# A change to a kernel

A Trainium2 kernel in raw Bass. Each change is traced through the code before it is run; then its result is given, and at the end why.

## The inputs

From the reference program:

~~~python
kernel_name = 'mk_decoder_preln_d1_seqx_r4_2c1977'
~~~

The reference program's inputs, by name, type and shape:

~~~text
x: float32 [4, 1024, 256]
ctx_1024: float32 [4, 64, 256]
mask_Bx1x1xS2_ik0: int32 [4, 1, 1, 64]
mask_1x1xSxS2_ik0: int32 [1, 1, 1024, 64]
L0_attn_q_proj_w: float32 [256, 256]
L0_attn_k_proj_w: float32 [256, 256]
L0_attn_v_proj_w: float32 [256, 256]
L0_attn_b_proj_w: float32 [4, 256]
L0_attn_q_conv_w: float32 [256, 4]
L0_attn_k_conv_w: float32 [256, 4]
L0_attn_v_conv_w: float32 [256, 4]
L0_attn_fir_short_w: float32 [4, 64, 3]
L0_attn_fir_long_w: float32 [4, 64, 31]
L0_attn_fg_w1: float32 [256, 448]
L0_attn_fg_b1: float32 [256]
L0_attn_fg_w2: float32 [4, 256]
L0_attn_fg_b2: float32 [4]
L0_attn_logit_temp: float32 [1]
L0_attn_o_norm_w: float32 [64]
L0_attn_o_proj_w: float32 [256, 256]
L0_xattn_Wq: float32 [256, 256]
L0_xattn_bq: float32 [256]
L0_xattn_Wk: float32 [256, 256]
L0_xattn_bk: float32 [256]
L0_xattn_Wv: float32 [256, 256]
L0_xattn_bv: float32 [256]
L0_ffn_gate_w: float32 [8, 256]
L0_ffn_lb_bias: float32 [8]
L0_ffn_expert_gate_w: float32 [8, 128, 256]
L0_ffn_expert_up_w: float32 [8, 128, 256]
L0_ffn_expert_down_w: float32 [8, 256, 128]
L0_ffn_shared_gate_w: float32 [256, 256]
L0_ffn_shared_up_w: float32 [256, 256]
L0_ffn_shared_down_w: float32 [256, 256]
~~~

## The kernel

This version passes the check below. Parts that the changes do not touch are left out, as marked.

~~~python
from contextlib import ExitStack
from itertools import cycle
import numpy as np
import concourse.bass as bass
from concourse import mybir
ALU = mybir.AluOpType
ACT = mybir.ActivationFunctionType
AX = mybir.AxisListType
F32 = mybir.dt.float32
BF16 = mybir.dt.bfloat16
I32 = mybir.dt.int32
P = 128
B, L, D = 4, 1024, 256
G = 2
GT = L // G
T = GT // P
NG = B * G
H, DH = 4, 64
HT = T * H
CK = D // P
CONV, FS, FL = 4, 3, 31
XH, XD, S2 = 16, 16, 64
NPAIR = XH // 2
E, EI = 8, 128
ES = 10
NEG = -1.0e9
MIN_LOCAL = 0.05
LEVELS = (1, 2, 4, 8, 16, 32, 64)
QB = 32
NQ = P // QB
HALF = QB // 2
# ... lines 32 to 45 stand in the diff
SLOTS = 256 * P
AHEAD = 6
assert E * max(REGION) + E - 1 <= 256
def columns(spec):
    at, out = 0, {}
    for name, width in spec:
        out[name] = (at, at + width)
        at += width
    return out, at
CONST, NCONST = columns([("ident", P), ("lower", P), ("upper", P)] + [(f"level{s}", P) for s in LEVELS]
                        + [("eye64", DH), ("headsel", 2), ("mean_s", P), ("mean_l", P), ("ones", P),
                           ("head16", 8), ("eye32", 32), ("before", E * E), ("past", 32)])
PARAM, NPARAM = columns([("conv", 6 * CONV), ("fir_s", CK * FS), ("fir_l", CK * FL), ("fg_b1", CK),
                         ("bq", CK), ("bk", CK), ("bv", D), ("fg_b2", 4), ("lb", E), ("temp", 1), ("onorm", 1)])
WEIGHT, NWEIGHT = columns([("k", CK * D), ("q", CK * D), ("v", CK * D), ("beta", CK * H), ("fg1", 4 * D),
                           ("fg2", CK * 4), ("o", CK * D), ("route", CK * E), ("xq", CK * D), ("xk", CK * D),
                           ("xv", CK * D)])
PER_GROUP = {
    "hs_stats_ready": 1, "hs_rstd_ready": 1, "hs_rows_ready": 1, "hs_stored": 16, "halo_ready": 1,
    "first_tap": 6, "conv_ready": 6, "act_ready": 6, "squares_ready": 4, "rnorm_ready": 1,
    "v_stored": 16, "v_spread": 2,
    "v_loaded": 16, "hs_loaded": 16, "long_loaded": 16,
    "gram_ready": 16, "diag_ready": 16, "units_ready": 1, "solved": 1, "diag_cleared": 4, "rows_ready": 8,
    "compact_ready": 1, "blocks_ready": 1, "short_done": 2, "delta_ready": 4, "exp_ready": 1, "gate_ready": 2,
    "mix_ready": 2, "osq_ready": 2, "oms_ready": 2, "orms_ready": 2, "on_ready": 1,
    "x_stats_ready": 2, "x_rstd_ready": 2, "x_rows_ready": 2, "mask_ready": 1, "top_ready": 8, "x2_ready": 1,
    "rows_added": 1, "scores_ready": 1, "prefix_ready": 1, "slots_ready": 1,
}
PER_BATCH = {"ctx_loaded": 48, "kblk_ready": 1, "kq0_stored": 16, "kq1_stored": 16, "kq0_loaded": 16,
             "kq1_loaded": 16, "long0_stored": 16, "long1_stored": 16, "long2_stored": 16, "long3_stored": 16}
def decoder(nc, x, ctxT, pad_row, pad_col, sub, subT, const_d, param_d, weight_d, ffn_d, out, x2_d, xnT_d):
    es = ExitStack()
    with es:
# ... lines 79 to 81 left out
        def sem(name):
            if name not in sems:
                sems[name] = es.enter_context(nc.semaphore(name))
            return sems[name]
# ... lines 86 to 93 left out
        slots_x = [nc.dram_tensor(f"slots_x{h}", (SLOTS, D), F32, kind="Internal").ap() for h in range(PARTS)]
        slots_y = [nc.dram_tensor(f"slots_y{h}", (NTILE[h] * P, D), F32, kind="Internal").ap() for h in range(PARTS)]
# ... lines 96 to 118 left out
        stats, mv, rstd = ([sb(f"{n}_{i}", [P, T] + w) for i in ("hs", "x")]
# ... lines 120 to 152 left out
        def region():
            at = [0]
            def take(*dims):
# ... lines 156 to 158 left out
                assert at[0] <= ARENA, at[0]
# ... lines 160 to 216 left out
        shift = take(PARTS, E)
        count = take(PARTS, E)
# ... lines 219 to 222 left out
        region_at = take(PARTS, E)
# ... lines 224 to 228 left out
        words = [take(NWORD3 + NWORD8).bitcast(I32) for _ in range(PARTS)]
        pad_f = take(E)
        pad_at = [take(E).bitcast(I32) for _ in range(PARTS)]
# ... lines 232 to 238 left out
        fg = [take(GT) for _ in range(2)]
        fh = [take(GT) for _ in range(2)]
        take(2 * CK * GT)
        routed = take(E, 3 * D)
        xin = take(8, D)
# ... lines 244 to 261 left out
        S = wt[:, T * 2 * P:T * 2 * P + 4 * P].rearrange("p (s i c) -> p s i c", s=2, i=2)
        assert T * 2 * P + 4 * P <= WEIGHT["beta"][0]
        def window(M, at, width=P):
# ... lines 265 to 297 left out
            def link(self, ins):
                self.after(self.step(ins))
# ... lines 300 to 325 left out
        def _(pe):
# ... lines 327 to 714 left out
            def tile_experts(h):
                pe.wait_ge(sem("tiles_ready"), h + 1)
                for k in range((NTILE[h] + 7) // 8):
                    w_ = pe.value_load(words[h][0:1, NWORD3 + k:NWORD3 + k + 1], min_val=0, max_val=8 ** 8 - 1)
                    for j in range(8):
                        if 8 * k + j < NTILE[h]:
                            tile_w[TILE0[h] + 8 * k + j] = (w_ >> (3 * j)) & 7
            gate_up = routed.rearrange("p e (s c n) -> p e s c n", s=3, c=CK)
            flat = routed.rearrange("p e n -> p (e n)")
            def rows_turned(n):
                o = open_bank(pe, f"xT.{n}", 0)
                pe.wait_ge(sem(f"xin{n % 8}_loaded"), 16 * (n // 8 + 1))
                for c in range(CK):
                    last = tr(o[:, c * P:(c + 1) * P], xin[:, n % 8, c * P:(c + 1) * P], ident)
                full(last, f"xT.{n}")
            def gate_and_up(n):
                o = open_bank(pe, f"gu.{n}", 1 + n % 2)
                drained(pe, f"xT.{n}")
                for c in range(CK):
                    last = mm(o[:, 0:2 * EI].rearrange("p (s n) -> p s n", s=2), xTs[:, n % 2, c, :],
                              gate_up[:, bass.ds(tile_w[n], 1), 0:2, c, :].rearrange("p e s n -> p (e s) n"),
                              start=c == 0, stop=c == CK - 1)
                full(last, f"gu.{n}")
            def hidden_turned(n):
                o = open_bank(pe, f"hT.{n}", 3)
                drained(pe, f"gu.{n}")
                full(tr(o[:, 0:P], hm[:, n % 2, :], ident), f"hT.{n}")
            def down(n):
                o = open_bank(pe, f"y.{n}", 7)
                drained(pe, f"hT.{n}")
# ... lines 745 to 757 stand in the diff
            at_step = [-2]
            def steps(k):
                for _ in range(k):
                    tile_step(at_step[0])
                    at_step[0] += 1
            context, rows, queries, masked_scores, turned_scores, values, turned, routing = cross(NG - 1)
            positions(NG - 2)
            pe.wait_ge(ffn_loaded, 16 * E)
            tile_experts(0)
            steps(5)
            rows()
            steps(1)
            queries()
            steps(1)
            for t in range(T):
                masked_scores(t)
                steps(2)
                turned_scores(t)
                steps(1)
                values(t)
                steps(1)
            steps(4)
            turned()
            routing()
            steps(2)
            late_in(NG - 1, (None, None))
            steps(2)
            late_out(NG - 1, (None, None))
            positions(NG - 1)
            steps(8)
            n = "weights.0"
            o = open_bank(pe, n, next(cross_bank))
# ... lines 790 to 796 stand in the diff
            act.wait_ge(setup_pool, N_POOL_SETUP)
            act.wait_ge(setup_dve, 1)
            act.activation(rtemp[:, 1:2], rtemp[:, 0:1], ACT.Exp, scale=-1.0).then_inc(sem("temp_exp"), 1)
            act.wait_ge(sem("temp_exp"), 1)
            act.activation(rtemp[:, 2:3], rtemp[:, 1:2], ACT.Ln, bias=cst("ones")[:, 0:1]).then_inc(sem("temp_ln"), 1)
            def evac(out_, in_, name, func=ACT.Copy, **kw):
                free(act.activation(out_, in_, func, **kw), name)
            def hidden_rows(i):
                for c in range(CK):
                    n = f"hsT{c}.{i}"
                    o = filled(act, n)
                    if c == 0 and i:
                        act.wait_ge(sem("hs_stored"), 16 * i)
                        act.wait_ge(sem("beta_done"), i)
                    evac(hsT[:, c, :], o[:, :], n)
            def project(i, j):
                n = f"proj{j}.{i}"
                o = filled(act, n)
                act.wait_ge(sem("halo_ready"), i + 1)
                ins = act.activation(pre[:, j, CONV - 1:], o[:, :], ACT.Copy)
                free(ins, n)
                drained(act, n)
                k = 6 * i + j
                if k >= 4:
                    act.wait_ge(sem("act_ready"), k - 3)
                at = PARAM["conv"][0] + j * CONV
                done(act.activation(cv[:, k % 4, :], pre[:, j, 0:GT], ACT.Copy, scale=param[:, at:at + 1]),
                     "first_tap")
            def silu(i, j):
# ... lines 826 to 967 left out
                for k in range(2):
                    act.wait_ge(sem("mix_ready"), 2 * i + k + 1)
                    done(act.activation(osq[:, 2 * k:2 * k + 2, :], om[:, 2 * k:2 * k + 2, :], ACT.Square), "osq_ready")
                for c in range(CK):
                    n = f"oT{c}.{i}"
                    o = filled(act, n)
                    evac(h1T[:, c, :], o[:, :], n)
                if ahead:
                    front_blocks(i + 1)
            for t in range(T):
                front_values(0, t)
                long_filter(0, t)
            for k in range(4, 8):
                long_filter(0, k)
            for k in range(8):
                long_filter(1, k)
            act.wait_ge(phase, N_PHASE)
            act.wait_ge(setup_main, N_MAIN_SETUP)
            front_blocks(0)
            for i in range(NG):
                body(i, cross(i - 1) if i else None, i + 1 < NG)
            def rows_turned(n):
                o = filled(act, f"xT.{n}")
                if n >= 2:
                    filled(act, f"gu.{n - 2}")
                evac(xTs[:, n % 2, :, :], o[:, 0:D].rearrange("p (c t) -> p c t", c=CK), f"xT.{n}")
            def gate(n):
                o = filled(act, f"gu.{n}")
                if n >= 2:
# ... lines 997 to 1005 stand in the diff
                for _ in range(k):
                    tile_step(at_step[0])
                    at_step[0] += 1
            rows, probs, routing, router, late = cross(NG - 1)
            steps(5)
            rows()
            steps(1 + 1)
            for t in range(T):
                steps(2)
                probs(t)
                steps(2)
            steps(4)
            routing()
            router()
# ... lines 1020 to 1026 stand in the diff
            def once(ins):
                n_setup[0] += 1
                ins.then_inc(setup_pool, 1)
                pool.wait_ge(setup_pool, n_setup[0])
            once(pool.memset(minus_half[:, :], -0.5))
            once(pool.memset(eps[:, 0, :], 1e-5))
            once(pool.memset(eps[:, 1, :], 1e-12))
            once(pool.memset(ext, 0.0))
            once(pool.memset(zeros[:, :, :], 0.0))
            once(pool.memset(pre[:, :, 0:CONV - 1], 0.0))
            once(pool.memset(vS[:, :, :, :, 0:1], 0.0))
            once(pool.memset(vT[:, :, 0:FS - 1], 0.0))
            once(pool.memset(Va[:, :, :], 0.0))
            once(pool.memset(Va[0:64, :, 32:33], 1.0))
            once(pool.memset(Va[64:128, :, 33:34], 1.0))
            assert n_setup[0] == N_POOL_SETUP
            pool.wait_ge(tables_loaded, 16 * N_TABLES)
            own = Steps(pool, "pool_step")
            def norm_scale(i, tag, k):
                pool.wait_ge(sem(f"{tag}_stats_ready"), k)
                own.link(pool.tensor_tensor(rstd[i][:, :], mv[i][:, :, 1], eps[:, 0, 0:T], ALU.add))
                done(pool.tensor_tensor(rstd[i][:, :], rstd[i][:, :], minus_half[:, 0:T], ALU.pow),
                     f"{tag}_rstd_ready")
            def rnorm(i):
                drained(pool, f"stat.{i}")
                own.link(pool.tensor_tensor(rn[:, i, :, :], st[:, i, :, 0:8],
                                            eps[:, 1, 0:8].unsqueeze(1).broadcast_to([P, T, 8]), ALU.add))
                done(pool.tensor_tensor(rn[:, i, :, :], rn[:, i, :, :],
                                        minus_half[:, 0:8].unsqueeze(1).broadcast_to([P, T, 8]), ALU.pow),
# ... lines 1056 to 1071 left out
            def tile_tables():
# ... lines 1073 to 1077 left out
                for h in range(PARTS):
# ... lines 1079 to 1086 left out
            def scatter(i):
                pool.wait_ge(sem("slots_ready"), i + 1)
                for t in range(T):
                    for k in range(2):
                        pool.indirect_dma_start(
                            slots_x[PART[i]][:, :],
                            bass.IndirectOffsetOnAxis(ap=slot_at[:, i * T + t, k:k + 1], axis=0),
                            xn_f[:, t, :], None).then_inc(sem(f"scattered{PART[i]}"), 16)
            def pads(h):
                pool.wait_ge(sem("tiles_ready"), h + 1)
                for e in range(E):
                    pool.indirect_dma_start(
                        slots_x[h][:, :], bass.IndirectOffsetOnAxis(ap=pad_at[h][:, e:e + 1], axis=0),
                        const[:, 0:D], None).then_inc(sem(f"padded{h}"), 16)
# ... lines 1101 to 1127 left out
                    for r in range(NQ):
                        rr = slice(QB * r, QB * r + QB)
                        done(pool.tensor_copy(diag[rr, :, hh], A[rr, hh, rr].rearrange("p h j -> p j h")),
                             "diag_ready")
                        pool.wait_ge(sem("diag_ready"), HT * i + H * t + r + 1)
            def front_cleared(i):
                for r in range(NQ):
                    rr = slice(QB * r, QB * r + QB)
                    done(pool.memset(A[rr, :, rr], 0.0), "diag_cleared")
                    pool.wait_ge(sem("diag_cleared"), 4 * i + r + 1)
            def front_steps(i, x=None):
                pool.wait_ge(sem("units_ready"), i + 1)
                for k in range(QB - 1, 0, -1):
                    m0 = k // 2
                    nm = HALF - m0
                    tmp = rank1[:, 0:nm * k].rearrange("p (m j) -> p m j", m=nm)
                    own.link(pool.tensor_tensor(tmp, rows32[:, m0:, k].unsqueeze(2).broadcast_to([P, nm, k]),
                                                units[:, 0:k, k].unsqueeze(1).broadcast_to([P, nm, k]), ALU.mult))
                    ins = pool.tensor_tensor(rows32[:, m0:, 0:k], rows32[:, m0:, 0:k], tmp, ALU.subtract)
                    if k > 1:
                        own.link(ins)
                    else:
                        done(ins, "solved")
                    if k == 15 and x is not None:
                        norm_scale(1, "x", 2 * x + 2)
            def body(i, x, ahead):
                if x is not None:
                    norm_scale(1, "x", 2 * x + 1)
                if i == 0:
# ... lines 1157 to 1164 stand in the diff
                        h = PART[i - 2]
                        pool.wait_ge(sem(f"scattered{h}"), 32 * T * (i - 1 - FIRST[h]))
                    front_solve(i + 1)
                    front_steps(i + 1, x)
                elif x is not None:
                    norm_scale(1, "x", 2 * x + 2)
                for k in range(2):
                    pool.wait_ge(sem("oms_ready"), 2 * i + k + 1)
                    hh = slice(k * HT // 2, (k + 1) * HT // 2)
                    done(pool.tensor_tensor(orn[:, hh], oss[:, hh], minus_half[:, hh], ALU.pow), "orms_ready")
                if ahead:
                    front_cleared(i + 1)
            front_rows(0)
            front_solve(0)
            pool.sem_inc(sem("first_rows_set"), 1)
            front_cleared(0)
            pool.wait_ge(phase, N_PHASE)
            for i in range(NG):
                body(i, i - 1 if i else None, i + 1 < NG)
            norm_scale(1, "x", 2 * NG - 1)
            scatter(NG - 2)
            norm_scale(1, "x", 2 * NG)
            scatter(NG - 1)
            pads(PARTS - 1)
            def gather(i):
                h = PART[i]
                if i == FIRST[h]:
                    pool.wait_ge(sem("results_placed"), h + 1)
                    for k in range(T):
                        pool.wait_ge(sem(f"ys{k}_stored"), 16 * len(range(k, TILE0[h + 1], T)))
                for t in range(T):
                    if i >= 2:
                        pool.wait_ge(sem("gathered_used"), (i - 2) * T + t + 1)
                    for k in range(2):
                        pool.indirect_dma_start(
                            gathered[:, i % 2, t, k, :], None, slots_y[h][:, :],
                            bass.IndirectOffsetOnAxis(ap=result_at[:, i * T + t, k:k + 1], axis=0))\
# ... lines 1202 to 1205 left out
        def _(dve):
# ... lines 1207 to 1266 left out
            def weights_scaled():
# ... lines 1268 to 1273 left out
                assert n_setup[0] == N_DVE_SETUP, n_setup
# ... lines 1275 to 1326 left out
                dve.wait_ge(sem("diag_ready"), HT * (i + 1))
# ... lines 1328 to 1351 left out
            def cross(i):
# ... lines 1353 to 1396 left out
                def scores(t):
                    for c in range(CK):
# ... lines 1399 to 1402 left out
                        done(V.tensor_reduce(mine, ov, AX.X, ALU.max), "top_ready")
# ... lines 1404 to 1426 left out
                def rows3():
                    if i:
                        h = PART[i - 1]
                        dve.wait_ge(sem(f"scattered{h}"), 32 * T * (i - FIRST[h]))
# ... lines 1431 to 1454 left out
            def ranks(i):
# ... lines 1456 to 1463 left out
                link(V.tensor_tensor(flat, flat, cst("before").unsqueeze(1).broadcast_to([P, T, E * E]), ALU.mult))
                link(V.tensor_tensor(above, above, equal, ALU.add))
                link(V.tensor_reduce(rank[:, i * T:(i + 1) * T, :], above, AX.X, ALU.add))
                step(V.tensor_scalar(sel, rank[:, i * T:(i + 1) * T, :], 2.0, None, ALU.is_lt))
                if i != FIRST[PART[i]]:
# ... lines 1469 to 1477 left out
            def slots(i):
                n = f"pos.{i}"
                o = filled(dve, n)
                ins = V.tensor_tensor(slot, o[:, 0:T * E].rearrange("p (t e) -> p t e", t=T),
                                      region_at[:, PART[i], :].unsqueeze(1).broadcast_to([P, T, E]), ALU.add)
                if i + 1 == FIRST[PART[i] + 1]:
                    step(ins)
                    ins = V.tensor_copy(count[:, PART[i], :], o[:, T * E:T * E + E])
# ... lines 1486 to 1492 left out
                link(V.tensor_reduce(mine.rearrange("p t k -> p k t"), picked, AX.X, ALU.add))
                done(V.tensor_copy(slot_at[:, i * T:(i + 1) * T, :], mine), "slots_ready")
            def tiles(h):
                NL, NJ = T * LEN[h], 8 * NWORD8
                cnt = count[:, h, :]
                full_tiles = scratch[:, 0:E * NL].rearrange("p (e l) -> p e l", e=E)
                link(V.tensor_tensor(full_tiles, cnt.unsqueeze(2).broadcast_to([P, E, NL]),
                                     level[:, 0:NL].unsqueeze(1).broadcast_to([P, E, NL]), ALU.is_gt))
                link(V.tensor_reduce(n_tiles, full_tiles, AX.X, ALU.add))
                earlier = scratch[:, 0:E * E].rearrange("p (e f) -> p e f", e=E)
                link(V.tensor_tensor(earlier, cst("before").rearrange("p (e f) -> p e f", e=E),
                                     n_tiles.unsqueeze(1).broadcast_to([P, E, E]), ALU.mult))
                link(V.tensor_reduce(ends[:, 0, :], earlier, AX.X, ALU.add))
                link(V.tensor_tensor(ends[:, 1, :], ends[:, 0, :], n_tiles, ALU.add))
                link(V.tensor_scalar(shift[:, h, :], ends[:, 0, :], float(P), -1.0, ALU.mult, ALU.add))
                past = scratch[:, 0:NJ * E].rearrange("p (j e) -> p j e", e=E)
                link(V.tensor_tensor(shift[:, h, :], shift[:, h, :], region_at[:, h, :], ALU.subtract))
                step(V.tensor_scalar(ends[:, 0, :], n_tiles, -1.0, float(REGION[h]), ALU.mult, ALU.add))
                link(V.tensor_tensor(past, tile_no.unsqueeze(2).broadcast_to([P, NJ, E]),
                                     ends[:, 1, :].unsqueeze(1).broadcast_to([P, NJ, E]), ALU.is_ge))
                link(V.tensor_reduce(tile_of[:, 0, :], past, AX.X, ALU.add))
                step(V.scalar_tensor_tensor(tile_of[:, 1, :], tile_of[:, 0, :], float(E - 1), tile_pow8,
                                            ALU.min, ALU.mult))
                link(V.tensor_tensor(past, past, ends[:, 0, :].unsqueeze(1).broadcast_to([P, NJ, E]), ALU.mult))
                link(V.tensor_reduce(tile_of[:, 2, :], past, AX.X, ALU.add))
                link(V.tensor_tensor(tile_of[:, 3, :], tile_of[:, 2, :], tile_no, ALU.add))
                link(V.tensor_tensor(tile_of[:, 3, 0:3 * NWORD3], tile_of[:, 3, 0:3 * NWORD3], tile_pow3, ALU.mult))
                step(V.tensor_reduce(words_f[:, 0:NWORD3], tile_of[:, 3, 0:3 * NWORD3].rearrange("p (w k) -> p w k", k=3),
                                     AX.X, ALU.add))
                step(V.tensor_reduce(words_f[:, NWORD3:], tile_of[:, 1, :].rearrange("p (w k) -> p w k", k=8),
                                     AX.X, ALU.add))
                link(V.scalar_tensor_tensor(pad_f, region_at[:, h, :], row_no[:, 0:1], cnt, ALU.add, ALU.add))
                step(V.tensor_copy(words[h], words_f))
                link(V.tensor_copy(pad_at[h], pad_f))
                dve.sem_inc(sem("tiles_ready"), 1)
            def results_at(h):
                tt = slice(FIRST[h] * T, FIRST[h + 1] * T)
                n_ = LEN[h] * T
                mine = scratch.rearrange("p (k t e) -> p k t e", k=2, e=E)[:, :, 0:n_, :]
                for k in range(2):
                    last = step(V.scalar_tensor_tensor(mine[:, k, :, :], rank[:, tt, :], float(k),
                                                       shift[:, h, :].unsqueeze(1).broadcast_to([P, n_, E]),
                                                       ALU.is_equal, ALU.mult))
                after(last)
                own_ = slot_f[:, tt, :].rearrange("p t k -> p k t")
                both = picked.rearrange("p k t e -> p k (t e)")[:, :, 0:n_]
                link(V.tensor_reduce(both, mine, AX.X, ALU.add))
                link(V.tensor_tensor(own_, own_, both, ALU.add))
                link(V.tensor_copy(result_at[:, tt, :], slot_f[:, tt, :]))
                dve.sem_inc(sem("results_placed"), 1)
            def body(i, x, ahead):
# ... lines 1544 to 1571 left out
                    for t in range(T):
                        n = f"solve{t}{q}.{i}"
                        o = filled(dve, n)
                        drained(dve, f"solve{t}0.{i}")
                        tt = slice(t * H, (t + 1) * H)
                        free(V.tensor_tensor(UW[:, tt, :], Y[:, tt, :], o[:, :].rearrange("p (h c) -> p h c", h=H),
                                             ALU.subtract), n)
                solve(1)
                if x:
                    queries()
                solve(2)
                if x:
                    scores(0)
                solve(3)
                if x:
                    scores(1)
                for t in range(T):
                    n = f"wa{t}.{i}"
                    o = filled(dve, n)
                    V.tensor_tensor(kqi[:, :, 1, t * P:(t + 1) * P], kqi[:, :, 1, t * P:(t + 1) * P],
                                    o[:, 0:256].rearrange("p (i c) -> p i c", i=2), ALU.subtract)
                    for r in range(2):
                        rr = slice(DH * r, DH * r + DH)
                        last = V.tensor_tensor(MT[rr, t, :, rr],
                                               cst("eye64", rr).unsqueeze(1).broadcast_to([DH, 2, DH]),
                                               o[rr, 256:384].rearrange("p (i c) -> p i c", i=2), ALU.subtract)
                    free(last, n)
                    if x and t == 2:
                        values(0)
# ... lines 1601 to 1609 stand in the diff
                    free(V.tensor_tensor(delta[:, t, :].rearrange("p (h c) -> p h c", h=H),
                                         o[:, 0:D].rearrange("p (h c) -> p h c", h=H),
                                         rn[:, i, t, 0:4].unsqueeze(2).broadcast_to([P, H, DH]), ALU.mult), n)
                    drained(dve, n)
                    done(V.tensor_reduce(dm[:, t, :], delta[:, t, :].rearrange("p (h c) -> p c h", h=H),
                                         AX.X, ALU.add), "delta_ready")
                for t in range(T):
                    if ahead and t < 2:
                        front_gram(i + 1, 2 * t)
                        front_gram(i + 1, 2 * t + 1)
                    if x and t == 2:
                        values(2)
                    outputs(t)
                    if x and t == 1:
                        scores(3)
                if ahead:
                    front_units(i + 1)
                if x:
                    values(3)
                    row_stats()
                    rows3()
                n = f"logit.{i}"
                o = filled(dve, n)
                free(V.tensor_tensor(gw[:, 2, :, :], o[:, 0:T * 4].rearrange("p (t k) -> p t k", t=T),
                                     prm("fg_b2").unsqueeze(1).broadcast_to([P, T, 4]), ALU.add), n)
                drained(dve, n)
                link(V.tensor_scalar(gw[:, 3, :, :], gw[:, 2, :, :], rtemp[:, 5:6], None, ALU.mult))
                link(V.tensor_reduce(gs[:, 0, :], gw[:, 3, :, :], AX.X, ALU.max))
                done(V.tensor_tensor(gw[:, 0, :, :], gw[:, 3, :, :],
                                     gs[:, 0, :].unsqueeze(2).broadcast_to([P, T, 4]), ALU.subtract), "gate_ready")
                dve.wait_ge(sem("exp_ready"), i + 1)
                link(V.tensor_reduce(gs[:, 1, :], gw[:, 1, :, :], AX.X, ALU.add))
# ... lines 1642 to 1648 left out
                link(V.tensor_reduce(gs[:, 1, :], gw[:, 5, :, :], AX.X, ALU.add))
# ... lines 1650 to 1675 left out
                for k in range(2):
                    dve.wait_ge(sem("osq_ready"), 2 * i + k + 1)
                    sums = gw[:, 7, 2 * k:2 * k + 2, :].rearrange("p a b -> p (a b)")
                    link(V.tensor_reduce(sums, osq[:, 2 * k:2 * k + 2, :].rearrange("p t (h c) -> p (t h) c", h=H),
                                         AX.X, ALU.add))
# ... lines 1681 to 1706 left out
            front_units(0)
            first_solve()
            long_turned(1)
            dve.wait_ge(sem("long_ready"), CK * NG)
            dve.sem_inc(phase, 1)
            dve.wait_ge(phase, N_PHASE)
            for ins in (V.memset(Tf, 0.0), V.memset(MT, 0.0), V.memset(S, 0.0)):
                ins.then_inc(setup_main, 1)
            dve.wait_ge(setup_main, N_MAIN_SETUP)
            front_compact(0)
            for i in range(NG):
                body(i, cross(i - 1) if i else None, i + 1 < NG)
            (masks, rows2, anykey, queries, context, scores, values, row_stats, rows3, routing, late,
             late_added) = cross(NG - 1)
            NT_ = NG * T
            def product(n):
                o = filled(dve, f"gu.{n}")
                dve.wait_ge(sem("tile_gate"), n + 1)
                if n >= 2:
                    filled(dve, f"hT.{n - 2}")
                free(V.tensor_tensor(hm[:, n % 2, :], o[:, EI:2 * EI], hg[:, n % 2, :], ALU.mult), f"gu.{n}")
            def hidden_turned(n):
                o = filled(dve, f"hT.{n}")
                if n >= 2:
                    filled(dve, f"y.{n - 2}")
                free(V.tensor_copy(hT[:, n % 2, :], o[:, 0:P]), f"hT.{n}")
            def result(n):
                o = filled(dve, f"y.{n}")
                if n >= T:
# ... lines 1736 to 1744 stand in the diff
                if n in PIECES:
                    combines(1)
            at_step = [-2]
            def steps(k):
                for _ in range(k):
                    tile_step(at_step[0])
                    at_step[0] += 1
            def combine(i, t):
                acc = facc[i]
                dve.wait_ge(sem(f"gathered{i % 2}{t}"), 32 * (i // 2 + 1))
                if i < NG - 2 and t == 0:
                    dve.wait_ge(sem(f"acc{i}_loaded"), 16)
                for k in range(2):
                    ins = V.scalar_tensor_tensor(acc[:, t, :], gathered[:, i % 2, t, k, :],
                                                 coef[:, i * T + t, k:k + 1], acc[:, t, :], ALU.mult, ALU.add)
                    if k == 0:
                        link(ins)
                    else:
                        ins.then_inc(sem("gathered_used"), 1)
            combined = [0]
            def combines(n_):
                for _ in range(n_):
                    if combined[0] == 0:
                        dve.wait_ge(sem("coef_ready"), 1)
                    combine(*divmod(combined[0], T))
                    combined[0] += 1
            def weight_sums():
                selw = pairs[:, 0, :, :, :].rearrange("p t e f -> p (t e f)").rearrange("p (t e) -> p t e", e=E)
                den = hsT[:, 0, 0:3 * NT_].rearrange("p (s t) -> p s t", s=3)
                sums = gw[:, 0, :, :].rearrange("p t k -> p (t k)")
                link(V.scalar_tensor_tensor(selw, rank, 2.0, route[:, :, :], ALU.is_lt, ALU.mult))
                link(V.tensor_reduce(den[:, 0, :], selw, AX.X, ALU.add))
                link(V.tensor_scalar(den[:, 1, :], den[:, 0, :], 1e-8, None, ALU.add))
                link(V.reciprocal(den[:, 2, :], den[:, 1, :]))
                link(V.tensor_tensor(selw, selw, den[:, 2, :].unsqueeze(2).broadcast_to([P, NT_, E]), ALU.mult))
                V.tensor_reduce(sums[:, 0:E], selw.rearrange("p t e -> p e t"), AX.X, ALU.add)\
                    .then_inc(sem("route_sums"), 1)
            def weights():
# ... lines 1783 to 1789 stand in the diff
                free(V.tensor_tensor(wm[:, 0:E], o[:, 0:E], wm[:, E:2 * E], ALU.mult), "weights.0")
                drained(dve, "weights.0")
                for k in range(2):
                    link(V.scalar_tensor_tensor(mine, rank, float(k), wm[:, 0:E].unsqueeze(1).broadcast_to([P, NT_, E]),
                                                ALU.is_equal, ALU.mult))
                    ins = V.tensor_reduce(coef[:, :, k], mine, AX.X, ALU.add)
                    if k == 0:
                        link(ins)
                    else:
                        ins.then_inc(sem("coef_ready"), 1)
            masks()
            slots(NG - 2)
            steps(5)
            rows2()
            anykey()
            steps(1)
            queries()
            steps(1)
            for t in range(T):
                scores(t)
                steps(4)
                values(t)
            row_stats()
            steps(4)
            rows3()
            routing()
            ranks(NG - 1)
            steps(2)
            late()
            steps(2)
            late_added()
            slots(NG - 1)
            tiles(PARTS - 1)
            steps(4)
            weight_sums()
            steps(4)
# ... lines 1826 to 1832 stand in the diff
            def load_rows(i):
                b, g = divmod(i % NG, G)
                sp.dma_start(xt[:, g, :, :], x[b, g * GT:(g + 1) * GT, :].rearrange("(t p) d -> p t d", p=P))\
                    .then_inc(sem(f"x{g}_loaded"), 16)
            def load_context(b):
                done(sp.dma_start(ctx[:, :, :], ctxT[b, :, :, :]), "ctx_loaded", 16)
                done(sp.dma_start(padr[:, :], pad_row[b, :, :]), "ctx_loaded", 16)
                done(sp.dma_start(padc[:, :], pad_col[b, :, :]), "ctx_loaded", 16)
            sp.dma_start(const[:, 0:LV0], const_d[:, 0:LV0]).then_inc(tables_loaded, 16)
            sp.dma_start(const[:, LV0:], const_d[:, LV1:]).then_inc(tables_loaded, 16)
            sp.dma_start(param[:, :], param_d).then_inc(tables_loaded, 16)
            load_rows(0)
            sp.dma_start(wt[:, 0:FIRST_WEIGHTS], weight_d[:, 0:FIRST_WEIGHTS]).then_inc(first_loaded, 16)
            sp.dma_start(wt[:, FIRST_WEIGHTS:], weight_d[:, FIRST_WEIGHTS:]).then_inc(w_loaded, 16)
            load_rows(1)
            sp.dma_start(subi, sub.rearrange("(t p) k -> p t k", p=P)).then_inc(w_loaded, 16)
            sp.dma_start(subTi, subT).then_inc(w_loaded, 16)
            ei = CONST["eye32"][0]
            for half in range(P // HALF):
                src = const_d[half % 2:QB:2, ei:ei + QB].unsqueeze(0).broadcast_to([HALF, HALF, QB])
                sp.dma_start(start32[HALF * half:HALF * (half + 1), :, :], src).then_inc(start_loaded, 16)
            load_context(0)
            def passed():
                sp.sem_inc(sem("sp_passed"), 1)
            def load_kq(i):
                if i >= 2:
                    drained(sp, f"out{T - 1}.{i - 2}")
                done(sp.dma_start(kq[i % 2][:, :, :, :], kq_d[i, :, :, :, :]), f"kq{i % 2}_loaded", 16)
            def load_v(i):
# ... lines 1862 to 1906 left out
            for n in ("kq0_stored", "kq1_stored") + tuple(f"long{k}_stored" for k in range(4)):
# ... lines 1908 to 1927 left out
            for h in range(PARTS):
                none = slots_x[h][E * REGION[h] * P:(E * REGION[h] + E - 1) * P, :]
# ... lines 1930 to 1949 left out
                    load_v(i + 1)
                if i:
                    load_late(i - 1)
                if i + 1 == NG:
                    load_experts()
                else:
                    load_hs(i + 1)
                    load_long(i + 1)
                if i and i + 1 < NG:
                    store_rows(i - 1)
                    reload_rows(i + 1)
                    if i % G == 1:
                        sp.wait_ge(sem("kblk_ready"), i // G + 1)
                        load_context(i // G + 1)
            tile_at = {}
            def load_acc(i):
                b, g = divmod(i, G)
                sp.dma_start(facc[i], x2_d[b, g, :, :, :]).then_inc(sem(f"acc{i}_loaded"), 16)
            def store_out(i):
                b, g = divmod(i, G)
                sp.wait_ge(sem("gathered_used"), (i + 1) * T)
                sp.dma_start(out[b, g * GT:(g + 1) * GT, :].rearrange("(t p) d -> p t d", p=P),
                             facc[i]).then_inc(sem("out_stored"), 16)
            def tile_rows(h):
                sp.wait_ge(sem("tiles_ready"), h + 1)
                for k in range((NTILE[h] + 2) // 3):
                    w_ = sp.value_load(words[h][0:1, k:k + 1], min_val=0, max_val=256 ** 3 - 1)
                    for j in range(3):
                        tile_at[TILE0[h] + 3 * k + j] = (w_ >> (8 * j)) & 255
# ... lines 1979 to 1988 stand in the diff
                    .then_inc(sem(f"ys{n % T}_stored"), 16)
            def part_ready(h):
                sp.wait_ge(sem(f"scattered{h}"), 32 * T * LEN[h])
                sp.wait_ge(sem(f"padded{h}"), 16 * E)
                tile_rows(h)
            sp.wait_ge(ffn_stored, 16 * PARTS)
            part_ready(0)
            for n in range(AHEAD):
                load_tile(n)
            sp.wait_ge(sem("mix_ready"), 2 * NG)
            sp.wait_ge(sem("x2_stored"), 16 * (NG - 2))
# ... lines 2000 to 2009 stand in the diff
                    store_out(stored)
                    stored += 1
            for i in range(stored, NG):
                store_out(i)
            sp.wait_ge(sem("out_stored"), 16 * NG)
        wrong = {n: (counted.get(n), k * m) for d, m in ((PER_GROUP, NG), (PER_BATCH, B)) for n, k in d.items()
                 if counted.get(n) != k * m}
        assert not wrong, wrong
def constants():
    c = np.zeros((P, NCONST), np.float32)
    p, q = np.arange(P)[:, None], np.arange(P)[None, :]
    def put(name, v):
        a, z = CONST[name]
        c[:, a:z] = v
    put("ident", p == q)
    put("lower", q < p)
    put("upper", p <= q)
    for s in LEVELS:
        put(f"level{s}", (p // (2 * s) == q // (2 * s)) & (p // s % 2 == 1) & (q // s % 2 == 0))
    put("eye64", p % DH == q[:, :DH])
    put("headsel", p // DH == q[:, :2])
    put("mean_s", (p % DH == q) / H)
    put("mean_l", (p % DH == q - DH) / H)
    put("ones", 1.0)
    put("head16", p // XD == q[:, :8])
    put("eye32", p % 32 == q[:, :32])
    e, f = np.arange(E)[:, None], np.arange(E)[None, :]
    put("before", (f < e).reshape(1, -1))
    return c
# ... lines 2039 to 2093 left out
~~~

## The check

Each version is built for the chip and then run in the instruction-level simulator with its race detector on. The run must end, and the outputs must be finite and agree with the reference within bounds. A version can fail by a data race, a semaphore race, a deadlock, NaN or inf, wrong values, a read of memory that it has not written, or a refusal by the build. The simulator fills memory that was never written with NaN and refuses most reads of bytes that still belong to an earlier tile. The race detector takes semaphore waits and drains, with what follows from them, as order. Queue order serves between TensorE's matmuls and transposes, except in the row-tile case below; on another engine it does not order a compute instruction's write after an earlier compute instruction's read, whatever the distance. It also counts as data races, when nothing orders them, two engines on one PSUM bank and 32-partition quadrant, reads included; two matmuls from different row tiles of one tiling mode into one bank and quadrant; and two Pool instructions in which different Q7 cores both read or both write the same 16 partitions, the cores being counted from each operand's start partition. A wait on an engine's compute instruction covers its earlier compute instructions. Most reads of SBUF or PSUM bytes last written under another tensor's name are refused, padding included.

## Change 1, to the kernel above

~~~diff
--- before.py
+++ after.py
@@ -32,14 +32,17 @@
 NBLK = L // QB
 GB = GT // QB
 EXT = 2 * QB
-PARTS = 2
-FIRST = (0, 6, NG)
+PARTS = 3
+FIRST = (0, 4, 6, NG)
 LEN = tuple(FIRST[h + 1] - FIRST[h] for h in range(PARTS))
 PART = tuple(h for h in range(PARTS) for _ in range(LEN[h]))
 REGION = tuple(LEN[h] * T + 1 for h in range(PARTS))
 NTILE = tuple(LEN[h] * T * 2 + E - 1 for h in range(PARTS))
-TILE0 = (0, NTILE[0], NTILE[0] + NTILE[1])
-PIECES = tuple(s for s in range(TILE0[1] + 5, TILE0[2] + 1) if s % 6)
+TILE0 = tuple(sum(NTILE[:h]) for h in range(PARTS + 1))
+PART_OF = tuple(h for h in range(PARTS) for _ in range(NTILE[h]))
+NT_ALL = TILE0[PARTS]
+PIECES = tuple(s for s in range(TILE0[1] + 6, TILE0[PARTS] + 1) if s % 3)[:FIRST[PARTS - 1] * T]
+assert PIECES[FIRST[1] * T] > TILE0[2]
 NWORD3 = (max(NTILE) + 2) // 3
 NWORD8 = (3 * NWORD3 + 7) // 8
 NLEVEL = T * max(LEN)
@@ -745,13 +748,13 @@
                 full(mm(o[:, 0:D], hT[:, n % 2, :], flat[:, bass.ds(tile_w[n] * (3 * D) + 2 * D, D)],
                         start=True, stop=True), f"y.{n}")
             def tile_step(n):
-                if n + 1 == TILE0[1]:
-                    tile_experts(1)
-                if n + 2 < TILE0[2]:
+                if n + 1 in TILE0[1:PARTS]:
+                    tile_experts(PART_OF[n + 1])
+                if n + 2 < NT_ALL:
                     rows_turned(n + 2)
-                if 0 <= n + 1 < TILE0[2]:
+                if 0 <= n + 1 < NT_ALL:
                     gate_and_up(n + 1)
-                if 0 <= n < TILE0[2]:
+                if 0 <= n < NT_ALL:
                     hidden_turned(n)
                 if 0 <= n - 1:
                     down(n - 1)
@@ -790,7 +793,7 @@
             pe.wait_ge(sem("route_sums"), 1)
             full(mm(o[:, 0:E], cst("ones"), gw[:, 0, :, :].rearrange("p t k -> p (t k)")[:, 0:E],
                     start=True, stop=True), n)
-            steps(TILE0[2] + 1 - at_step[0])
+            steps(NT_ALL + 1 - at_step[0])
         @block.scalar
         def _(act):
             act.wait_ge(tables_loaded, 16 * N_TABLES)
@@ -997,9 +1000,9 @@
                     drained(act, f"gu.{n - 2}")
                 act.activation(hg[:, n % 2, :], o[:, 0:EI], ACT.Silu).then_inc(sem("tile_gate"), 1)
             def tile_step(n):
-                if n + 2 < TILE0[2]:
+                if n + 2 < NT_ALL:
                     rows_turned(n + 2)
-                if 0 <= n + 1 < TILE0[2]:
+                if 0 <= n + 1 < NT_ALL:
                     gate(n + 1)
             at_step = [-2]
             def steps(k):
@@ -1020,7 +1023,7 @@
             steps(2)
             late()
             steps(2)
-            steps(TILE0[2] + 1 - at_step[0])
+            steps(NT_ALL + 1 - at_step[0])
         @block.gpsimd
         def _(pool):
             n_setup = [0]
@@ -1157,8 +1160,8 @@
                     tile_tables()
                 if i >= 2:
                     scatter(i - 2)
-                if i == FIRST[1] + 1:
-                    pads(0)
+                if i - 1 in FIRST[1:PARTS]:
+                    pads(PART[i - 2])
                 if ahead:
                     front_rows(i + 1)
                     if i >= 2:
@@ -1601,9 +1604,9 @@
                 if x:
                     scores(2)
                     values(1)
-                if i == FIRST[1] + 1:
-                    tiles(0)
-                    results_at(0)
+                if i - 1 in FIRST[1:PARTS]:
+                    tiles(PART[i - 2])
+                    results_at(PART[i - 2])
                 def outputs(t):
                     n = f"out{t}.{i}"
                     o = filled(dve, n)
@@ -1736,9 +1739,9 @@
                     dve.wait_ge(sem(f"ys{n % T}_stored"), 16 * (n // T))
                 free(V.tensor_copy(ys[:, n % T, :], o[:, 0:D]), f"y.{n}")
             def tile_step(n):
-                if 0 <= n + 1 < TILE0[2]:
+                if 0 <= n + 1 < NT_ALL:
                     product(n + 1)
-                if 0 <= n < TILE0[2]:
+                if 0 <= n < NT_ALL:
                     hidden_turned(n)
                 if 0 <= n - 1:
                     result(n - 1)
@@ -1783,7 +1786,7 @@
                 mine = pairs[:, 1, :, :, :].rearrange("p t e f -> p (t e f)").rearrange("p (t e) -> p t e", e=E)
                 tot = gw[:, 1, :, :].rearrange("p t k -> p (t k)")
                 wm = gw[:, 2, :, :].rearrange("p t k -> p (t k)")
-                link(V.tensor_tensor(tot[:, 0:E], count[:, 0, :], count[:, 1, :], ALU.add))
+                link(V.tensor_reduce(tot[:, 0:E], count.rearrange("p h e -> p e h"), AX.X, ALU.add))
                 link(V.tensor_scalar(tot[:, E:2 * E], tot[:, 0:E], 1.0, None, ALU.max))
                 link(V.reciprocal(wm[:, E:2 * E], tot[:, E:2 * E]))
                 o = filled(dve, "weights.0")
@@ -1826,7 +1829,7 @@
             weights()
             steps(12)
             results_at(PARTS - 1)
-            steps(TILE0[2] + 1 - at_step[0])
+            steps(NT_ALL + 1 - at_step[0])
             combines(NG * T - combined[0])
         @block.sync
         def _(sp):
@@ -1979,10 +1982,10 @@
             def load_tile(n):
                 if n >= 8:
                     filled(sp, f"xT.{n - 8}")
-                sp.dma_start(xin[:, n % 8, :], slots_x[n >= TILE0[1]][bass.ds(tile_at[n] * P, P), :])\
+                sp.dma_start(xin[:, n % 8, :], slots_x[PART_OF[n]][bass.ds(tile_at[n] * P, P), :])\
                     .then_inc(sem(f"xin{n % 8}_loaded"), 16)
             def store_tile(n):
-                h = int(n >= TILE0[1])
+                h = PART_OF[n]
                 s = n - TILE0[h]
                 drained(sp, f"y.{n}")
                 sp.dma_start(slots_y[h][s * P:(s + 1) * P, :], ys[:, n % T, :])\
@@ -2000,10 +2003,10 @@
             for i in range(NG - 2):
                 load_acc(i)
             stored = 0
-            for n in range(TILE0[2]):
-                if n + AHEAD == TILE0[1]:
-                    part_ready(1)
-                if n + AHEAD < TILE0[2]:
+            for n in range(NT_ALL):
+                if n + AHEAD in TILE0[1:PARTS]:
+                    part_ready(PART_OF[n + AHEAD])
+                if n + AHEAD < NT_ALL:
                     load_tile(n + AHEAD)
                 store_tile(n)
                 if stored < NG and T * stored + T - 1 < len(PIECES) and PIECES[T * stored + T - 1] + 1 < n:
~~~

### Trace

**Step 1. Hunks in order.**
- Constants: `PARTS = 3`, `FIRST = (0, 4, 6, NG)`; new `TILE0`, `PART_OF`, `NT_ALL`, `PIECES`. They reach slots_x/slots_y, words, pad_at, shift, count, region_at, scattered{h}, padded{h}.
- PE `tile_step`: `tile_experts` at two boundaries; limits become NT_ALL, in the tail `steps` too.
- ACT: limits only.
- Pool body: `pads(PART[i - 2])` when i-1 is 4 or 6.
- DVE body: `tiles` and `results_at` at the same i; limits become NT_ALL.
- `weights`: two-part add becomes a reduce over count.
- SP: PART_OF indexes slots_x and slots_y; `part_ready` at each boundary.

**Step 2. Numbers.** NG=8, T=4. LEN=(4,2,2), PART=(0,0,0,0,1,1,2,2), REGION=(17,9,9), NTILE=(39,23,23), TILE0=(0,39,62,85), NT_ALL=85. NWORD3=13, NWORD8=5 (before: 19 and 8). The slot assert gives 8*17+7=143, below 256. PIECES is 46,47,49,50,52,53,55,56,58,59,61,62,64,65,67,68,70,71,73,74,76,77,79,80: 24 entries. `PIECES[16]`=70 exceeds 62, so the new assert holds.

**Step 3. Space and table shapes.** Words go from 2*27 to 3*18 words, both 54. shift, count, region_at and pad_at grow by 8 words each, 128 bytes in all; tables sized by NWORD3/NWORD8 shrink. In `tiles`, NJ=40 and `3 * NWORD3`=39 fits tile_of's 40 columns. `picked` offers 32 columns for n_=16. The width of scratch is left out; tiles need 320 columns and results_at 2*16*8=256, both less than the former 512 and 384.

**Step 4. Are tiles(0) and tiles(1) given a finished count?** `slots(i)` copies count when `i + 1 == FIRST[PART[i] + 1]`: i=3,5,7. After the loop comes `slots(NG - 2)`, and Pool's body i does `scatter(i - 2)`, so body 5 covers slots(3) and body 7 slots(5). The new condition fires at i=5 with PART[3]=0 and at i=7 with PART[5]=1. tiles(2) follows `slots(NG - 1)`. tiles_ready therefore counts 1,2,3 in part order, as do results_placed and the waits `h + 1`.

**Step 5. Does pads(0) in body 5 starve the front of group 6?** Formerly pads(0) ran at i=7 with ahead false; now Pool sits in `pool.wait_ge(sem("tiles_ready"), h + 1)` before `front_rows(6)`. DVE reaches tiles(0) after scores(2), values(1), needing Pool's `norm_scale(1, "x", 2 * x + 1)`, which stands at the head of Pool's body. The second norm_scale sits in front_steps and feeds rows3, printed after outputs. DVE's `front_gram(i + 1, ...)`, which front_solve's diagonal copies rest on, also comes after tiles(0). No printed line makes tiles(0) wait for front_rows(6); front_rows' own lines are left out. The same order serves i=7, without the front.

**Step 6. Scatter counts.** Pool body 5: h=PART[3]=0, wait 128*4. Body 6: h=1, 128*(5-4)=128. DVE rows3 with cross index 4: h=0, 512, met by scatter(3), issued before pads in Pool body 5. Index 5: h=1, 128. Index 7: h=2, 128, met by scatter(6) after Pool's loop. scatter(5) waits for slots_ready 6, issued by DVE after its 128 wait on scattered1, so no later DMA can fill that count.

**Step 7. Tile numbers at the boundaries.** tile_rows(1) reads (23+2)//3=8 words, 24 entries, and so writes tile_at[62] with a stray value. part_ready(2) comes at n=56 and rewrites entry 62 before `load_tile(62)`. tile_rows(0) makes 13*3=39 entries exactly. PE: tile_experts(1) at n=38 precedes gate_and_up(39); tile_experts(2) at n=61 precedes gate_and_up(62). SP's value loads number 13+8+8=29 against 27 before; the register limit is not shown.

**Step 8. Combines before results_at(2).** DVE steps before `weights()` are 5+1+1+16+4+2+2+4+4=39, so at_step is 37, and `steps(12)` runs 37 to 48. Pieces 46 and 47 fall inside, before `results_at(PARTS - 1)`. Does combine(0,0) need it? gather(0) waits results_placed >= 1, met in body 5, then ys counts of 10,10,10,9 stores (tiles 0..38). result(38) runs at step 39. coef_ready is raised in `weights()` before step 37; acc0_loaded is issued by SP before its tile loop. Nothing waits for the later line. Its write of result_at covers columns 24..31 while gather(0) reads 0..3.

**Step 9. Middle and last trips.** Piece 70 is combine(4,0): gather(4) needs results_placed 2 and stores of tiles 0..61; result(61) is step 62. store_tile(61) lies behind part_ready(2) at n=56, whose tiles(2) DVE ran before step 37. SP's store_out(0) comes at n=52, waiting gathered_used 4 from step 50; store_tile(52) has already waited on a result from step 53. store_out(5) comes at n=82, after step 80. gather(6) needs all 85 tiles; result(84) is step 85, the last, then `combines(8)`. No cycle.

**Step 10. Shared ys semaphores.** Could tile 40's store count towards tile 36's 160 on ys0? result(40) waits `16 * (n // T)`=160 first, so the store is issued only after tile 36 landed. The Trainium skill's DMA page warns of exactly two flights on one semaphore; this wait keeps one per slot.

**Step 11. Earlier gathers against memory.** gather(0) now begins after tile 38, no longer after 54. Formerly ys54 lay behind SP's wait for the last part's scatters; now scatter(7) may still be reading xn_f. That matters if gathered shares bytes with xn_f or with scratch. gathered's allocation is left out, so nothing is concluded. The part-0 rows it reads are stored under the ys waits, while later stores go to slots_y[1] and [2].

**Step 12. The weights reduce.** `count.rearrange("p h e -> p e h")` gives [P,8,3], reduced on X to [P,8] in F32: a VectorE free-axis reduce in SBUF, legal. count[:,0..2] are written in slots(3), (5), (7), and tiles read them through linked instructions earlier.

**Step 13. Setup per part.** pad_at, words and the `none` rows loop over PARTS; `ffn_stored, 16 * PARTS` matches if each h makes one store, whose line is left out. Filler rows reach 8*17+6=142, inside SLOTS.

**Step 14. Weighing.** No printed line gives a fault. The riskiest new access is the early indirect DMA into gathered, with combines at 46 and 47; its inputs are closed by `pool.wait_ge(sem(f"ys{k}_stored"), ...)` and the coef_ready wait. What remains is hidden aliasing of gathered or scratch, a possible race. The forecast is a pass.

Verdict before the run: it passes the check (chance of passing: 77 in 100).

### Result

The version failed with a data race.

~~~text
RaceCondition: Serialization hazard (Pool instruction with Q7 core 2 reading SBUF partitions 32-47 then Pool instruction with Q7 core 0 reading SBUF partitions 32-47): the earlier instruction completes at semaphore $194 >= 128 and engine Pool has only waited for $194 >= 0 when the current instruction issues; two Q7 cores both reading, or both writing, the same 16 SBUF partitions at the same time can corrupt data and hang the Pool engine (seen on trn2 hardware). Make the Pool engine wait for the earlier instruction's completion before it issues the current one.
Earlier instruction:
I-11711 :  PL DMACopy out=[dt.float32@slots_x0_set:[[256, 32768], [1, 256]]] in=[dt.float32@const_set:[[970, 128], [1, 256]], dt.int32@arena_set+33095:[[33572, 128], [1, 1]], R[Pool_last_index_11709]] queue=qPoolDynamic mode=Copy oob_is_err=True cce_op=AluOpType.bypass single_packet=False ant_dge_precooked=False  update:S[padded0]+=16
Current instruction:
I-11738 :  PL TensorCopy wait:S[diag_ready]>=97 out=[dt.float32@arena_set+1092736:[[33572, 32], [16, 32], [1, 4]]] in=[dt.float32@arena_set+1082528:[[33572, 32], [1, 32], [128, 4]]]  update:S[diag_ready]++1
~~~

## Trying a fix

The message pairs a pads DMA (out `slots_x0`, update `padded0`, no wait by Pool, 128 needed, which is 16 * E) with a TensorCopy waiting for `diag_ready` >= 97. As HT * 6 is 96, that copy is `front_solve(6)` at t=0, r=1. Its operand starts at partition 32, so core 0 reads partitions 32-47, which core 2 reads for the 128-partition DMA. The new condition `i - 1 in FIRST[1:PARTS]` puts pads(0) in body 5, where `ahead` holds; formerly it ran in body 7, with no front behind it. Pool waits there for `scattered0` only. It must also wait for all eight pads before front_solve's copies; beside the scattered wait, front_rows(6) still goes between. Body 7 and the final pads have no quadrant copies after them in the printed lines.

~~~diff
--- before.py
+++ after.py
@@ -1168,4 +1168,6 @@
                         h = PART[i - 2]
                         pool.wait_ge(sem(f"scattered{h}"), 32 * T * (i - 1 - FIRST[h]))
+                        if i - 1 in FIRST[1:PARTS]:
+                            pool.wait_ge(sem(f"padded{h}"), 16 * E)
                     front_solve(i + 1)
                     front_steps(i + 1, x)
~~~

At i=5, h is PART[3]=0, and the eight pads bring `padded0` to exactly 128, with no later increment. The DMAs are already issued and need nothing further from Pool, so no deadlock arises. The front's copies and memsets then follow completion. No memory or count is added. What remains is a second fault hidden behind this one, such as the earlier gathers sharing bytes with xn_f or scratch, whose allocation is left out. Chance of passing: 77 in 100.

The patched version passed the check.

The run confirms that one added wait lets the version pass, and that the check finds no second fault behind the first; the patched version was not run on a chip. The patch cures the fault and keeps all of the change. It gives up the overlap of the part-0 pads with `front_solve(6)` and what follows on Pool. Directly after `pads(PART[i - 2])` the wait would serve too, but would also hold back `front_rows(6)`.

## Why change 1 failed

The rule that decides is in the check's text and in the message: two Pool instructions in which different Q7 cores both read, or both write, the same 16 partitions need a completion wait or an explicit drain between them, and the cores count from each operand's start partition. Before the change, the printed Pool work after `pads(0)` starts at partition 0.

Two cores reading one 16-partition block is a real trn2 hazard, which by the message can corrupt data and hang the Pool engine. Whether core 2 itself reads that block in this DMA on a chip is not shown.

The trace in hindsight. Step 5 is true in what it says but stops short. It wrote "Formerly pads(0) ran at i=7 with ahead false", so it had the decisive difference, but it asked only whether the move starves a wait. It did not ask which partitions and cores the new neighbours on Pool's queue share.

The printed code shows `pads` with no wait after its DMAs, and quadrant copies that use `rr = slice(QB * r, QB * r + QB)` and so start at 32, 64 and 96 after the first. The wait on `scattered{h}` in the same branch, which step 6 counted, already separates the scatters from this front. Asking what the same branch owed to the pads would have found the gap.

Step 14's "No printed line gives a fault" is therefore false, and so is its claim that what remains is hidden aliasing: the unwaited reads of the pads remained too. Step 11's aliasing doubt was left open; the patched version keeps that order and passed the check.

To carry over. When a change gives a Pool instruction or DMA new neighbours on Pool's queue, count the Q7 cores of a compute instruction from each operand's start partition. Where different cores both read, or both write, the same 16 partitions, Pool must have waited for the earlier one's completion, which for a DMA is its full count, or an explicit drain must stand between them.
